# A change to a kernel

A Trainium2 kernel in Tile for eight cores. Each change is traced through the code before it is run; then its result is given, and at the end why.

## The inputs

From the reference program:

~~~python
kernel_name = 'mk_prb_d1_jaxref_r8_a4b6ab'
~~~

The reference program's inputs, by name, type and shape, before any split over the cores:

~~~text
L0_attn_hidden_states: bfloat16 [4, 256, 256]
L0_attn_w_qkv: bfloat16 [256, 8192]
L0_attn_w_z: bfloat16 [256, 4096]
L0_attn_w_b: bfloat16 [256, 32]
L0_attn_w_a: bfloat16 [256, 32]
L0_attn_w_out: bfloat16 [4096, 256]
L0_attn_conv_w: bfloat16 [8192, 4]
L0_attn_dt_bias: bfloat16 [32]
L0_attn_A_log: bfloat16 [32]
L0_attn_norm_weight: bfloat16 [128]
L0_ffn_router_w: bfloat16 [256, 8]
L0_ffn_w1: bfloat16 [8, 256, 1024]
L0_ffn_w2: bfloat16 [8, 512, 256]
L0_ffn_w_gate: bfloat16 [256, 1024]
L0_ffn_w_up: bfloat16 [256, 1024]
L0_ffn_w_down: bfloat16 [1024, 256]
~~~

## The kernel

This version passes the check below.

~~~python
import numpy as np
import ml_dtypes
import concourse.bass as bass
import concourse.tile as tile
from concourse import mybir
from concourse.kernels.custom_comms import mesh
A = mybir.AluOpType
AF = mybir.ActivationFunctionType
BF = mybir.dt.bfloat16
F32 = mybir.dt.float32
CORES = ("core_a", "core_b", "hbm")
def input_shard_spec():
    return {
        "L0_attn_w_z": (None, CORES),
        "L0_attn_w_b": (None, CORES),
        "L0_attn_w_a": (None, CORES),
        "L0_attn_w_out": (CORES, None),
        "L0_attn_dt_bias": (CORES,),
        "L0_attn_A_log": (CORES,),
        "L0_ffn_w1": (CORES, None, None),
        "L0_ffn_w2": (CORES, None, None),
        "L0_ffn_w_gate": (None, CORES),
        "L0_ffn_w_up": (None, CORES),
        "L0_ffn_w_down": (CORES, None),
    }
def bc(ap, axis, n):
    shape = list(ap.shape)
    shape[axis] = n
    return ap.broadcast_to(shape)
def _consts():
    p = np.arange(128)[:, None]
    f = np.arange(128)[None, :]
    ident = (p == f).astype(np.float32)
    sl = (p > f).astype(np.float32)
    u = (p <= f).astype(np.float32)
    neg = np.where(f < p, -30000.0, 0.0)
    nstr = np.where(f > p, -1.0, 0.0)
    c = np.arange(64)[None, :]
    q = p % 64
    ic = (q == c).astype(np.float32)
    bdn = np.where((c > q) & (c // 32 == q // 32), -1.0, 0.0)
    return np.concatenate([ident, sl, u, np.tile(neg, (1, 4)), nstr, ic, bdn], axis=1).astype(ml_dtypes.bfloat16)
def kernel(tc: tile.TileContext, ins: dict, outs: list) -> None:
    nc = tc.nc
    V, S, P, T = nc.vector, nc.scalar, nc.gpsimd, nc.tensor
    out = outs[0]
    g = lambda n: ins["L0_" + n]
    x_in = g("attn_hidden_states")
    groups = [list(range(8))]
    cdram = nc.inline_tensor(_consts(), name="cmasks")
    low_np = (np.arange(8)[None, :] < np.arange(8)[:, None]).astype(ml_dtypes.bfloat16)
    lowdram = nc.inline_tensor(np.ascontiguousarray(low_np), name="lowmask")
    with tc.sbuf_pool(name="sb", bufs=1) as sb, tc.sbuf_pool(name="wk", bufs=2) as wk, \
            tc.psum_pool(name="pa", bufs=2) as pap, tc.psum_pool(name="pg", bufs=4) as pgp, \
            tc.psum_pool(name="pf", bufs=2) as pfp:
        def pa(dtype=F32):
            return pap.tile([128, 512 if dtype == F32 else 1024], dtype, name="pa", tag="pa")
        def pg(dtype=F32):
            return pgp.tile([128, 512 if dtype == F32 else 1024], dtype, name="pg", tag="pg")
        def pf(dtype=F32):
            return pfp.tile([128, 512 if dtype == F32 else 1024], dtype, name="pf", tag="pf")
        turn = [0]
        def evx():
            turn[0] += 1
            return "AADAD"[turn[0] % 5] == "A"
        def evac(e, out, in_):
            (S.copy if e else V.tensor_copy)(out=out, in_=in_)
        act_groups = [[]]
        def grouped(**kw):
            ins_ = S.activation(**kw).ins
            if len(act_groups) > 1:
                for e in act_groups[-2]:
                    tc.add_manual_dep(ins_, e.name, mybir.DependencyInfo(mybir.DependencyClass.NoSync, mybir.DependencyReason.DATA), reason="table order")
            act_groups[-1].append(ins_)
        def expln(**kw):
            grouped(**kw)
        def silu(out, in_):
            grouped(out=out, in_=in_, func=AF.Silu)
        def evacn(e, out, in_):
            if e:
                S.activation(out=out, in_=in_, func=AF.Copy, scale=-1.0)
            else:
                V.tensor_scalar(out=out, in0=in_, scalar1=-1.0, scalar2=None, op0=A.mult)
        kt = lambda ap: ap.rearrange("(k p) c -> p k c", p=128)
        xs = sb.tile([128, 8, 256], BF, name="xs", tag="xs")
        xv = x_in[:, :, :].rearrange("b (h p) d -> p (b h) d", p=128)
        nc.sync.dma_start(out=xs[:, 0:4, :], in_=xv[:, 0:4, :])
        nc.scalar.dma_start(out=xs[:, 4:8, :], in_=xv[:, 4:8, :])
        cm = sb.tile([128, 3 * 128 + 512 + 256], BF, name="cm")
        nc.scalar.dma_start(out=cm[:], in_=cdram[:, :])
        ident, SL, U = cm[:, 0:128], cm[:, 128:256], cm[:, 256:384]
        NEG4, NSTR, IC, BDN = cm[:, 384:896], cm[:, 896:1024], cm[:, 1024:1088], cm[:, 1088:1152]
        wsm = sb.tile([128, 2, 17], BF, name="wsm")
        dtA = sb.tile([128, 2, 4], BF, name="dtA")
        P.dma_start(out=dtA[:, 0, :], in_=bc(g("attn_dt_bias")[:].rearrange("(o c) -> o c", o=1), 0, 128))
        P.dma_start(out=dtA[:, 1, :], in_=bc(g("attn_A_log")[:].rearrange("(o c) -> o c", o=1), 0, 128))
        nc.sync.dma_start(out=wsm[:, :, 9:13], in_=kt(g("attn_w_a")[:, :]))
        nc.sync.dma_start(out=wsm[:, :, 13:17], in_=kt(g("attn_w_b")[:, :]))
        pid = nc.sync.partition_id()
        wqkv, cwd = g("attn_w_qkv"), g("attn_conv_w")
        wqk = sb.tile([128, 2, 2, 256], BF, name="wqk")
        wv_ = sb.tile([128, 2, 512], BF, name="wv_")
        cw = sb.tile([128, 8, 4], BF, name="cw")
        for q in range(2):
            nc.sync.dma_start(out=wqk[:, :, q, :], in_=kt(wqkv[:, bass.ds(pid * 256 + 2048 * q, 256)]))
        for q in range(2):
            nc.sync.dma_start(out=cw[:, 2 * q:2 * q + 2, :], in_=cwd[bass.ds(pid * 256 + 2048 * q, 256), :].rearrange("(t p) j -> p t j", p=128))
        nc.sync.dma_start(out=wsm[:, :, 0:8], in_=kt(g("ffn_router_w")[:, :]))
        nc.sync.dma_start(out=wsm[:, :, 8:9], in_=kt(g("ffn_router_w")[:, bass.ds(pid, 1)]))
        lowm = sb.tile([128, 8], BF, name="lowm")
        nc.sync.dma_start(out=lowm[:], in_=bc(lowdram[bass.ds(pid, 1), :], 0, 128))
        nc.sync.dma_start(out=wv_[:], in_=kt(wqkv[:, bass.ds(pid * 512 + 4096, 512)]))
        nc.sync.dma_start(out=cw[:, 4:8, :], in_=cwd[bass.ds(pid * 512 + 4096, 512), :].rearrange("(t p) j -> p t j", p=128))
        wz = sb.tile([128, 2, 512], BF, name="wz")
        nc.sync.dma_start(out=wz[:], in_=kt(g("attn_w_z")[:, :]))
        w1 = sb.tile([128, 2, 1024], BF, name="w1")
        nc.sync.dma_start(out=w1[:], in_=g("ffn_w1")[0, :, :].rearrange("(k p) c -> p k c", p=128))
        wga, wup = sb.tile([128, 2, 128], BF, name="wga"), sb.tile([128, 2, 128], BF, name="wup")
        nc.sync.dma_start(out=wga[:], in_=kt(g("ffn_w_gate")[:, :]))
        nc.sync.dma_start(out=wup[:], in_=kt(g("ffn_w_up")[:, :]))
        w2 = sb.tile([128, 4, 256], BF, name="w2")
        nc.sync.dma_start(out=w2[:], in_=g("ffn_w2")[0, :, :].rearrange("(k p) c -> p k c", p=128))
        wdn = sb.tile([128, 256], BF, name="wdn")
        nc.sync.dma_start(out=wdn[:], in_=g("ffn_w_down")[:, :])
        wo = sb.tile([128, 4, 256], BF, name="wo")
        nc.sync.dma_start(out=wo[:], in_=kt(g("attn_w_out")[:, :]))
        nw = sb.tile([128, 1], BF, name="nw")
        nc.sync.dma_start(out=nw[:], in_=g("attn_norm_weight")[:].rearrange("(p o) -> p o", o=1))
        xo = sb.tile([128, 2, 128], BF, name="xo")
        nc.sync.dma_start(out=xo[:], in_=x_in[:, :, :].rearrange("(b e) s d -> b s e d", e=2)[bass.ds(pid // 4, 1), bass.ds(((pid // 2) % 2) * 128, 128), :, bass.ds((pid % 2) * 128, 128)].rearrange("b p e d -> (b p) e d"))
        S.preload_act_table_set("natural_log_exp_and_others")
        ones = sb.tile([128, 128], BF, name="ones")
        V.memset(ones[:], 1.0)
        mhalf = sb.tile([128, 16], F32, name="mhalf")
        V.memset(mhalf[:], -0.5)
        phalf = sb.tile([128, 16], F32, name="phalf")
        V.memset(phalf[:], 0.5)
        mx = sb.tile([128, 8, 4, 260], BF, name="mx")
        V.memset(mx[:, :, :, 0:4], 0.0)
        TTF = [sb.tile([128, 4, 4, 128], BF, name=f"TTF{c}") for c in range(2)]
        warm = pa()
        for _ in range(12):
            T.matmul(warm[:].rearrange("p (h i) -> p h i", h=4), lhsT=ones[:], rhs=bc(ones[:].unsqueeze(1), 1, 4), start=True, stop=True)
        st = sb.tile([128, 8, 6], F32, name="st")
        mv = sb.tile([128, 8, 2], F32, name="mv")
        rstd = sb.tile([128, 8], F32, name="rstd")
        nmr = sb.tile([128, 8], F32, name="nmr")
        epsc = sb.tile([128, 1], F32, name="epsc")
        V.memset(epsc[:], 1e-5)
        xn = sb.tile([128, 8, 256], BF, name="xn", tag="xn")
        xrT = sb.tile([128, 2, 1024], BF, name="xrT", tag="xrT")
        xnT = sb.tile([128, 2, 1024], BF, name="xnT")
        for hf in range(2):
            for k in range(2):
                pt = pg(BF)
                for t in range(4):
                    T.transpose(pt[:, t * 128:(t + 1) * 128], xs[:, hf * 4 + t, k * 128:(k + 1) * 128], ident)
                S.copy(out=xrT[:, k, hf * 512:(hf + 1) * 512], in_=pt[:, 0:512])
        for hf in range(2):
            hs = slice(4 * hf, 4 * hf + 4)
            for t in range(4 * hf, 4 * hf + 4):
                V.bn_stats(out=st[:, t, :], in_=xs[:, t, :])
                V.bn_aggr(out=mv[:, t, :], in_=st[:, t, :])
            expln(out=rstd[:, hs], in_=mv[:, hs, 1], func=AF.Ln, bias=epsc[:])
            expln(out=rstd[:, hs], in_=rstd[:, hs], func=AF.Exp, scale=-0.5)
            V.scalar_tensor_tensor(out=nmr[:, hs], in0=mv[:, hs, 0], scalar=-1.0, in1=rstd[:, hs], op0=A.mult, op1=A.mult)
            for t in range(4 * hf, 4 * hf + 4):
                V.tensor_scalar(out=xn[:, t, :], in0=xs[:, t, :], scalar1=rstd[:, t:t + 1], scalar2=nmr[:, t:t + 1], op0=A.mult, op1=A.add)
            for k in range(2):
                pt = pg(BF)
                for t in range(4):
                    T.transpose(pt[:, t * 128:(t + 1) * 128], xn[:, hf * 4 + t, k * 128:(k + 1) * 128], ident)
                evac(k, xnT[:, k, hf * 512:(hf + 1) * 512], pt[:, 0:512])
        ps = pa()
        for t in range(8):
            for k in range(2):
                T.matmul(ps[:, t * 17:(t + 1) * 17], lhsT=xrT[:, k, t * 128:(t + 1) * 128], rhs=wsm[:, k, :], start=(k == 0), stop=(k == 1))
        cs_ps = pa()
        for k in range(2):
            T.matmul(cs_ps[:, 0:17], lhsT=ones[:], rhs=wsm[:, k, :], start=(k == 0), stop=(k == 1))
        cs = sb.tile([128, 17], F32, name="cs")
        V.tensor_copy(out=cs[:], in_=cs_ps[:, 0:17])
        pj = sb.tile([128, 8, 17], F32, name="pj")
        pj2 = sb.tile([128, 8, 17], F32, name="pj2")
        b8 = lambda ap, n: bc(ap.unsqueeze(2), 2, n)
        V.tensor_tensor(out=pj[:], in0=ps[:, 0:136].rearrange("p (t c) -> p t c", c=17), in1=b8(rstd[:], 17), op=A.mult)
        V.tensor_tensor(out=pj2[:], in0=b8(nmr[:], 17), in1=bc(cs[:].unsqueeze(1), 1, 8), op=A.mult)
        V.tensor_tensor(out=pj[:], in0=pj[:], in1=pj2[:], op=A.add)
        def proj(ct, mk=pf, flip=0):
            w = lambda k: wqk[:, k, ct // 2, (ct % 2) * 128:(ct % 2) * 128 + 128] if ct < 4 else wv_[:, k, (ct - 4) * 128:(ct - 3) * 128]
            for hf in range(2):
                pp = mk()
                for k in range(2):
                    T.matmul(pp[:], lhsT=w(k), rhs=xnT[:, k, hf * 512:(hf + 1) * 512], start=(k == 0), stop=(k == 1))
                evac((hf + flip) % 2, mx[:, ct, 2 * hf:2 * hf + 2, 4:260], pp[:].rearrange("p (b t) -> p b t", b=2))
        for c in range(2):
            P.memset(TTF[c][64:128, :, :, 0:64], 0.0)
        dg = sb.tile([128, 8, 4, 64], BF, name="dg", tag="dg")
        for c in range(8):
            P.tensor_tensor(out=dg[:, c, :, :], in0=bc(IC.unsqueeze(1), 1, 4), in1=bc(cw[:, c, :].unsqueeze(2), 2, 64), op=A.mult)
        for ct in (0, 2, 1, 3):
            proj(ct)
        ab = sb.tile([128, 2, 8, 4], F32, name="ab")
        aa = sb.tile([128, 8, 4], F32, name="aa")
        gg = sb.tile([128, 8, 4], F32, name="gg")
        g16 = sb.tile([128, 8, 4], BF, name="g16")
        beta = sb.tile([128, 8, 4], F32, name="beta")
        lnb = sb.tile([128, 8, 4], F32, name="lnb")
        eA = sb.tile([128, 4], F32, name="eA")
        h8 = lambda ap: bc(ap.unsqueeze(1), 1, 8)
        expln(out=eA[:], in_=dtA[:, 1, :], func=AF.Exp)
        V.tensor_tensor(out=aa[:], in0=pj[:, :, 9:13], in1=h8(dtA[:, 0, :]), op=A.add)
        V.scalar_tensor_tensor(out=ab[:, 0], in0=aa[:], scalar=-1.0, in1=aa[:], op0=A.mult, op1=A.max)
        V.tensor_scalar(out=ab[:, 1], in0=pj[:, :, 13:17], scalar1=-80.0, scalar2=None, op0=A.max)
        expln(out=ab[:], in_=ab[:], func=AF.Exp, scale=-1.0)
        V.tensor_scalar(out=beta[:], in0=ab[:, 1], scalar1=1.0, scalar2=None, op0=A.add)
        expln(out=ab[:], in_=ab[:], func=AF.Ln, bias=1.0)
        V.scalar_tensor_tensor(out=gg[:], in0=aa[:], scalar=0.0, in1=ab[:, 0], op0=A.max, op1=A.add)
        V.scalar_tensor_tensor(out=gg[:], in0=gg[:], scalar=-1.0, in1=h8(eA[:]), op0=A.mult, op1=A.mult)
        V.tensor_scalar(out=lnb[:], in0=ab[:, 1], scalar1=-1.0, scalar2=None, op0=A.mult)
        V.tensor_copy(out=g16[:], in_=gg[:])
        V.reciprocal(out=beta[:], in_=beta[:])
        E = sb.tile([128, 8, 4, 128], BF, name="E")
        NA = sb.tile([128, 8, 4, 128], BF, name="NA")
        E21 = sb.tile([128, 4, 2, 4, 128], BF, name="E21")
        LO, HI = slice(0, 64), slice(64, 128)
        hv2 = (LO, HI)
        EB = sb.tile([128, 2, 4, 4, 64], BF, name="EB")
        gUc = [sb.tile([128, 4, 4, 128], BF, name="gU0", tag="sq"), sb.tile([128, 4, 4, 128], BF, name="gU1")]
        gU = lambda t: gUc[t % 2][:, t // 2]
        def decay(t):
            sg = pa()
            T.matmul(sg[:], lhsT=ident, rhs=NEG4, start=True, stop=False)
            T.matmul(sg[:], lhsT=SL, rhs=gU(t).rearrange("p h i -> p (h i)"), start=False, stop=True)
            expln(out=E[:, t], in_=sg[:].rearrange("p (h i) -> p h i", h=4), func=AF.Exp)
        def bscale(t):
            for h in range(4):
                V.tensor_scalar(out=E[:, t, h, :], in0=E[:, t, h, :], scalar1=beta[:, t, h:h + 1], scalar2=None, op0=A.mult)
            for hv in hv2:
                P.tensor_tensor(out=EB[hv, t % 2, t // 2], in0=E[hv, t, :, hv], in1=bc(BDN[hv, :].unsqueeze(1), 1, 4), op=A.mult)
        def decay21(b):
            sg = pa()
            T.matmul(sg[:].rearrange("p (h i) -> p h i", h=4), lhsT=SL, rhs=bc(g16[:, 2 * b, :].unsqueeze(2), 2, 128), start=True, stop=False)
            T.matmul(sg[:], lhsT=ones[:], rhs=gU(2 * b + 1).rearrange("p h i -> p (h i)"), start=False, stop=True)
            expln(out=E21[:, b, 0], in_=sg[:].rearrange("p (h i) -> p h i", h=4), func=AF.Exp)
        for t in (0, 4, 2, 6):
            for h in range(4):
                V.tensor_scalar(out=gU(t)[:, h, :], in0=U, scalar1=gg[:, t, h:h + 1], scalar2=None, op0=A.mult)
            decay(t)
        for t in (0, 4, 2, 6):
            bscale(t)
        for t in (1, 5, 3, 7):
            P.tensor_tensor(out=gU(t), in0=bc(U.unsqueeze(1), 1, 4), in1=bc(g16[:, t, :].unsqueeze(2), 2, 128), op=A.mult)
        for t in (1, 5, 3, 7):
            decay(t)
            decay21(t // 2)
        rw = sb.tile([128, 8], BF, name="rw")
        m8 = sb.tile([128, 8, 8], F32, name="m8")
        for t in range(8):
            V.max(out=m8[:, t, :], in_=pj[:, t, 0:8])
        d2 = sb.tile([128, 8, 2], F32, name="d2")
        V.tensor_tensor(out=d2[:, :, 0], in0=m8[:, :, 1], in1=m8[:, :, 0], op=A.subtract)
        V.tensor_tensor(out=d2[:, :, 1], in0=pj[:, :, 8], in1=m8[:, :, 0], op=A.subtract)
        expln(out=d2[:], in_=d2[:], func=AF.Exp)
        for t in (1, 5, 3, 7):
            bscale(t)
        act_groups.append([])
        KQ = sb.tile([128, 2, 2, 2, 512], BF, name="KQ", tag="KQ")
        sq = sb.tile([128, 2, 2, 2, 512], BF, name="sq", tag="sq")
        def conv_kq(kh, kq):
                ct = (1 - kq) * 2 + kh
                pc = [pg(), pg()]
                for j in range(4):
                    for a in range(2):
                        for th in range(2):
                            T.matmul(pc[a][hv2[th], :].rearrange("p (b t) -> p b t", b=2), lhsT=dg[hv2[a], ct, j, :], rhs=mx[hv2[a], ct, 2 * th:2 * th + 2, 1 + j:257 + j], start=(j == 0), stop=(j == 3), tile_position=(64 * a, 64 * th))
                for a in range(2):
                    silu(out=KQ[:, kh, kq, a, :], in_=pc[a][:])
                V.tensor_tensor(out=sq[:, kh, kq], in0=KQ[:, kh, kq], in1=KQ[:, kh, kq], op=A.mult)
        with tc.high_priority(offset=120):
            for kh in range(2):
                for kq in range(2):
                    conv_kq(kh, kq)
        pss = [pg(), pg()]
        for kh in range(2):
            for kq in range(2):
                for bl in range(2):
                    for c in range(2):
                        col = ((bl * 2 + c) * 2 + kh) * 2 + kq
                        o = bl * 256 + c * 128
                        for a in range(2):
                            for th in range(2):
                                T.matmul(pss[th][:, col:col + 1], lhsT=sq[hv2[th], kh, kq, a, o:o + 128], rhs=ones[hv2[th], 0:1], start=(a == 0), stop=(a == 1), tile_position=(64 * th, 0))
        ssq = sb.tile([128, 4, 2, 2, 2], F32, name="ssq")
        for th in range(2):
            V.tensor_scalar(out=ssq[:, 2 * th:2 * th + 2].rearrange("p b c k q -> p (b c k q)"), in0=pss[th][:, 0:16], scalar1=1e-6, scalar2=None, op0=A.add)
        rk2 = sb.tile([128, 4, 2, 2], F32, name="rk2")
        V.reciprocal(out=rk2[:], in_=ssq[:, :, :, :, 0])
        rki = sb.tile([128, 4, 2, 2], F32, name="rki")
        P.tensor_tensor(out=rki[:], in0=ssq[:, :, :, :, 0], in1=phalf[:].rearrange("p (b c k) -> p b c k", b=4, c=2), op=A.pow)
        rqc = sb.tile([128, 4, 2, 2], F32, name="rqc")
        G1 = sb.tile([128, 4, 2, 2, 256], BF, name="G1")
        G2 = sb.tile([128, 4, 2, 2, 128], BF, name="G2")
        XTA = [sb.tile([128, 4, 2, 2, 64], BF, name=f"XTA{c}") for c in range(2)]
        def gscale(e, out, in_, sc):
            if e:
                S.activation(out=out, in_=in_, func=AF.Copy, scale=sc)
            else:
                V.tensor_scalar(out=out, in0=in_, scalar1=sc, scalar2=None, op0=A.mult)
        def gram(bl, c):
            n = 256 if c == 0 else 128
            G = G1 if c == 0 else G2
            o = bl * 256 + c * 128
            for kh in range(2):
                pp = [pg(), pg()]
                pv = [p_[:, 0:2 * n].rearrange("p (q t) -> p q t", q=2) for p_ in pp]
                for a in range(2):
                    for th in range(2):
                        T.matmul(pv[th], lhsT=KQ[hv2[th], kh, 0, a, o:o + 128], rhs=KQ[hv2[th], kh, :, a, o:o + n], start=(a == 0), stop=(a == 1), tile_position=(64 * th, 0))
                for th in range(2):
                    b = 2 * th + bl
                    gscale((kh + th) % 2, G[:, b, kh], pv[th], rk2[:, b, c, kh:kh + 1])
            for b in (bl, bl + 2):
                t = 2 * b + c
                for hv in hv2:
                    V.tensor_tensor(out=XTA[c][hv, b], in0=bc(G[hv, b, :, 0:1, hv], 2, 2), in1=EB[hv, c, b].rearrange("p (s m) j -> p s m j", s=2), op=A.mult)
        km = lambda ap: ap.rearrange("p (k m) i -> p k m i", k=2)
        def np_(t):
            b, c = t // 2, t % 2
            for q, dst in ((0, NA), (1, E)):
                src = G1[:, b, :, q, 0:128] if c == 0 else G2[:, b, :, q, :]
                P.tensor_tensor(out=km(dst[:, t]), in0=bc(src.unsqueeze(2), 2, 2), in1=km(E[:, t]), op=A.mult)
        def np21(b):
            for h in range(4):
                V.tensor_scalar(out=E21[:, b, 0, h, :], in0=E21[:, b, 0, h, :], scalar1=beta[:, 2 * b, h:h + 1], scalar2=None, op0=A.mult)
            for q in (1, 0):
                P.tensor_tensor(out=km(E21[:, b, q]), in0=bc(G1[:, b, :, q:q + 1, 128:256], 2, 2), in1=km(E21[:, b, 0]), op=A.mult)
        for bl in range(2):
            gram(bl, 0)
        vv = sb.tile([128, 8, 4, 128], BF, name="vv")
        vs = vv
        zs = sb.tile([128, 8, 512], BF, name="zs")
        act = sb.tile([128, 5, 1024], BF, name="act")
        xnR = sb.tile([128, 2, 1024], BF, name="xnR")
        def vconv(b):
            pc = [pf(), pf()]
            for c in range(2):
                for h in range(4):
                    o = (c * 4 + h) * 64
                    for j in range(4):
                        for a in range(2):
                            T.matmul(pc[a][:, o:o + 64], lhsT=mx[hv2[a], 4 + h, b, c * 128 + 1 + j:c * 128 + 129 + j], rhs=dg[hv2[a], 4 + h, j, :], start=(j == 0), stop=(j == 3), tile_position=(64 * a, 0))
            for a in range(2):
                silu(out=vv[:, 2 * b:2 * b + 2, :, 64 * a:64 * a + 64], in_=pc[a][:].rearrange("p (c h x) -> p c h x", c=2, h=4))
            for t in (2 * b, 2 * b + 1):
                for kh in range(2):
                    V.tensor_scalar(out=vs[:, t, 2 * kh:2 * kh + 2, :], in0=vv[:, t, 2 * kh:2 * kh + 2, :], scalar1=rki[:, t // 2, t % 2, kh:kh + 1], scalar2=None, op0=A.mult)
        def zproj(t):
            pz = pf()
            for k in range(2):
                T.matmul(pz[:], lhsT=xnT[:, k, t * 128:(t + 1) * 128], rhs=wz[:, k, :], start=(k == 0), stop=(k == 1))
            silu(out=zs[:, t, :], in_=pz[:])
        def glu(i, hf, mk):
            tk = slice(hf * 512, hf * 512 + 512)
            pgt = mk()
            for k in range(2):
                lw = w1[:, k, i * 128:(i + 1) * 128] if i < 4 else wga[:, k, :]
                T.matmul(pgt[:], lhsT=lw, rhs=xnT[:, k, tk], start=(k == 0), stop=(k == 1))
            sgl = wk.tile([128, 512], BF, name="sgl", tag="sgl")
            silu(out=sgl[:], in_=pgt[:])
            pu = mk()
            for k in range(2):
                lw = w1[:, k, 512 + i * 128:512 + (i + 1) * 128] if i < 4 else wup[:, k, :]
                T.matmul(pu[:], lhsT=lw, rhs=(xnR if i < 4 else xnT)[:, k, tk], start=(k == 0), stop=(k == 1))
            V.tensor_tensor(out=act[:, i, tk], in0=pu[:], in1=sgl[:], op=A.mult)
        def route():
            rt1 = sb.tile([128, 8, 8], F32, name="rt1")
            rt2 = sb.tile([128, 8, 8], F32, name="rt2")
            own = bc(pj[:, :, 8:9], 2, 8)
            V.tensor_tensor(out=rt1[:], in0=pj[:, :, 0:8], in1=own, op=A.is_equal)
            V.tensor_tensor(out=rt1[:], in0=rt1[:], in1=h8(lowm[:]), op=A.mult)
            V.tensor_tensor(out=rt2[:], in0=pj[:, :, 0:8], in1=own, op=A.is_gt)
            V.tensor_tensor(out=rt1[:], in0=rt1[:], in1=rt2[:], op=A.add)
            rank = sb.tile([128, 8], F32, name="rank")
            V.tensor_reduce(out=rank[:], in_=rt1[:], axis=mybir.AxisListType.X, op=A.add)
            den = sb.tile([128, 8], F32, name="den")
            V.tensor_scalar(out=den[:], in0=d2[:, :, 0], scalar1=1.0, scalar2=None, op0=A.add)
            V.reciprocal(out=den[:], in_=den[:])
            V.scalar_tensor_tensor(out=rank[:], in0=rank[:], scalar=1.5, in1=d2[:, :, 1], op0=A.is_lt, op1=A.mult)
            V.tensor_tensor(out=rw[:], in0=rank[:], in1=den[:], op=A.mult)
            rwb = sb.tile([128, 1024], BF, name="rwb")
            for hf in range(2):
                pw = pf()
                for t in range(4):
                    T.matmul(pw[:, t * 128:(t + 1) * 128], lhsT=bc(rw[:, 4 * hf + t:4 * hf + t + 1], 1, 128), rhs=ident, start=True, stop=True)
                S.copy(out=rwb[:, hf * 512:(hf + 1) * 512], in_=pw[:])
                for k in range(2):
                    P.tensor_tensor(out=xnR[:, k, hf * 512:(hf + 1) * 512], in0=xnT[:, k, hf * 512:(hf + 1) * 512], in1=rwb[:, hf * 512:(hf + 1) * 512], op=A.mult)
        wos = sb.tile([128, 4, 256], BF, name="wos")
        nwf = sb.tile([128, 1], F32, name="nwf")
        def prep():
            V.tensor_scalar(out=rqc[:], in0=ssq[:, :, :, :, 1], scalar1=1.28e-4, scalar2=None, op0=A.mult)
            V.tensor_copy(out=nwf[:], in_=nw[:])
            V.tensor_scalar(out=wos[:], in0=wo[:], scalar1=nwf[:, 0:1], scalar2=None, op0=A.mult)
        def lv0(c, p, st_):
            B0 = st_["B0"]
            for r in range(2):
                ps_ = pg()
                pv = ps_[:].rearrange("p (b m x) -> p b m x", b=2, m=2)
                for bi in range(2):
                    b = p + 2 * bi
                    for i in range(2):
                        tp = (64 * r, 64 * i)
                        T.matmul(pv[hv2[i], bi, :, 0:64], lhsT=IC[hv2[r], :], rhs=XTA[c][hv2[r], b, i, :, :], start=True, stop=True, tile_position=tp)
                        for m in range(2):
                            T.matmul(pv[hv2[i], bi, m, 64:128], lhsT=XTA[c][hv2[r], b, i, m, :], rhs=IC[hv2[r], :], start=True, stop=True, tile_position=tp)
                evac(evx(), B0[:, p::2, r], pv)
        def lv1(c, b, st_):
            B0, A1 = st_["B0"], st_["A1"]
            for r in range(2):
                ps_ = pg()
                pv = ps_[:, 0:384].rearrange("p (m x) -> p m x", m=2)
                for i in range(2):
                    tp = (64 * r, 64 * i)
                    T.matmul(pv[hv2[i], :, 64:128], lhsT=IC[hv2[r], :], rhs=B0[hv2[r], b, i, :, 0:64], start=True, stop=True, tile_position=tp, skip_group_check=True)
                    T.matmul(pv[hv2[i], :, 64:128], lhsT=IC[hv2[r], :], rhs=bc(IC[hv2[r], :].unsqueeze(1), 1, 2), start=False, stop=True, tile_position=tp, skip_group_check=True)
                    for m in range(2):
                        Xb, XTb = B0[hv2[r], b, i, m, 64:128], B0[hv2[r], b, i, m, 0:64]
                        T.matmul(pv[hv2[i], m, 0:64], lhsT=Xb, rhs=XTb, start=True, stop=True, tile_position=tp, skip_group_check=True)
                        T.matmul(pv[hv2[i], m, 128:192], lhsT=XTb, rhs=Xb, start=True, stop=True, tile_position=tp, skip_group_check=True)
                evac(evx(), A1[:, b, r], pv)
        def lvg(c, b, src, dst):
            for r in range(2):
                ps_ = pg()
                pv = ps_[:, 0:384].rearrange("p (m x) -> p m x", m=2)
                for i in range(2):
                    tp = (64 * r, 64 * i)
                    for m in range(2):
                        s_ = src[hv2[r], b, i, m, :]
                        T.matmul(pv[hv2[i], m, 0:128], lhsT=s_[:, 128:192], rhs=s_[:, 0:128], start=True, stop=True, tile_position=tp, skip_group_check=True)
                        T.matmul(pv[hv2[i], m, 128:192], lhsT=s_[:, 0:64], rhs=s_[:, 128:192], start=True, stop=True, tile_position=tp, skip_group_check=True)
                    T.matmul(pv[hv2[i], :, 64:128], lhsT=IC[hv2[r], :], rhs=src[hv2[r], b, i, :, 64:128], start=False, stop=True, tile_position=tp, skip_group_check=True)
                evac(evx(), dst[:, b, r], pv)
        def lv4(c, p, st_):
            A3, B4 = st_["A3"], st_["B4"]
            for r in range(2):
                ps_ = pg()
                pv = ps_[:].rearrange("p (b m x) -> p b m x", b=2, m=2)
                for bi in range(2):
                    b = p + 2 * bi
                    for i in range(2):
                        tp = (64 * r, 64 * i)
                        for m in range(2):
                            s_ = A3[hv2[r], b, i, m, :]
                            T.matmul(pv[hv2[i], bi, m, 0:64], lhsT=s_[:, 128:192], rhs=s_[:, 64:128], start=True, stop=True, tile_position=tp, skip_group_check=True)
                            T.matmul(pv[hv2[i], bi, m, 64:128], lhsT=s_[:, 0:64], rhs=s_[:, 128:192], start=True, stop=True, tile_position=tp, skip_group_check=True)
                        T.matmul(pv[hv2[i], bi, :, 0:64], lhsT=IC[hv2[r], :], rhs=A3[hv2[r], b, i, :, 64:128], start=False, stop=True, tile_position=tp, skip_group_check=True)
                        T.matmul(pv[hv2[i], bi, :, 64:128], lhsT=IC[hv2[r], :], rhs=bc(IC[hv2[r], :].unsqueeze(1), 1, 2), start=False, stop=True, tile_position=tp, skip_group_check=True)
                evac(evx(), B4[:, p::2, r], pv)
        def lv5(c, p, st_):
            B4, TS = st_["B4"], st_["TS"]
            for r in range(2):
                ps_ = pg()
                pv = ps_[:].rearrange("p (b m x) -> p b m x", b=2, m=2)
                for bi in range(2):
                    b = p + 2 * bi
                    for i in range(2):
                        tp = (64 * r, 64 * i)
                        for m in range(2):
                            tt, xi = B4[hv2[r], b, i, m, 0:64], B4[hv2[r], b, i, m, 64:128]
                            T.matmul(pv[hv2[i], bi, m, 0:64], lhsT=xi, rhs=tt, start=True, stop=True, tile_position=tp)
                            T.matmul(pv[hv2[i], bi, m, 64:128], lhsT=tt, rhs=xi, start=True, stop=True, tile_position=tp)
                bs, hs = slice(p, 4, 2), slice(2 * r, 2 * r + 2)
                e_ = evx()
                evac(e_, TS[:, bs, hs, :], pv[:, :, :, 64:128])
                evac(e_, TTF[c][LO, bs, hs, 0:64], pv[LO, :, :, 0:64])
                evac(e_, TTF[c][HI, bs, hs, 64:128], pv[HI, :, :, 0:64])
        def mrg1(c, p, st_):
            TS, W = st_["TS"], st_["W"]
            bs = slice(p, 4, 2)
            for a in range(2):
                r0, r1 = slice(64 * a, 64 * a + 32), slice(64 * a + 32, 64 * a + 64)
                ps_ = pg()
                pv = ps_[:, 0:256].rearrange("p (b h x) -> p b h x", b=2, h=4)
                for bi in range(2):
                    for h in range(4):
                        b = p + 2 * bi
                        T.matmul(pv[r1, bi, h, :], lhsT=NA[r0, 2 * b + c, h, r1], rhs=TS[r0, b, h, 0:32], start=True, stop=True, tile_position=(64 * a, 64 * a + 32))
                evacn(a, W[r1, bs], pv[r1])
        def mrg2(c, p, st_):
            TS, W = st_["TS"], st_["W"]
            bs = slice(p, 4, 2)
            for a in range(2):
                r0, r1 = slice(64 * a, 64 * a + 32), slice(64 * a + 32, 64 * a + 64)
                ps_ = pg()
                pv = ps_[:, 0:256].rearrange("p (b h x) -> p b h x", b=2, h=4)
                if a == 0:
                    ps3 = pg()
                    pv3 = ps3[:, 0:256].rearrange("p (b h x) -> p b h x", b=2, h=4)
                for bi in range(2):
                    for h in range(4):
                        b = p + 2 * bi
                        if a == 0:
                            T.matmul(pv3[r1, bi, h, :], lhsT=TTF[c][r1, b, h, r1], rhs=W[r1, b, h, :], start=True, stop=True, tile_position=(32, 32))
                        T.matmul(pv[r0, bi, h, :], lhsT=W[r1, b, h, :], rhs=TTF[c][r1, b, h, r1], start=True, stop=True, tile_position=(64 * a + 32, 64 * a))
                if a == 0:
                    evac(1, TS[r1, bs, :, 0:32], pv3[r1])
                evac(0, TTF[c][r0, bs, :, r1], pv[r0])
        def mrg3(c, p, st_):
            TS, W6 = st_["TS"], st_["W6"]
            ps_ = pg()
            pv = ps_[:].rearrange("p (b h x) -> p b h x", b=2, h=4)
            for bi in range(2):
                for h in range(4):
                    b = p + 2 * bi
                    T.matmul(pv[HI, bi, h, :], lhsT=NA[LO, 2 * b + c, h, HI], rhs=TS[LO, b, h, :], start=True, stop=True, tile_position=(0, 64))
            evacn(p, W6[HI, p::2], pv[HI])
        def mrg4(c, p, st_):
            W6 = st_["W6"]
            ps_ = pg()
            pv = ps_[:].rearrange("p (b h x) -> p b h x", b=2, h=4)
            for bi in range(2):
                for h in range(4):
                    b = p + 2 * bi
                    T.matmul(pv[LO, bi, h, :], lhsT=W6[HI, b, h, :], rhs=TTF[c][HI, b, h, HI], start=True, stop=True, tile_position=(64, 0))
            evac(1 - p, TTF[c][LO, p::2, :, HI], pv[LO])
        def wave_tiles(c):
            mk = lambda n, sh: sb.tile([128, 4] + sh, BF, name=f"{n}_{c}", tag="sq" if n == "A1" else n)
            return {"B0": mk("B0", [2, 2, 128]), "A1": mk("A1", [2, 2, 192]), "B2": mk("B2", [2, 2, 192]), "A3": mk("A3", [2, 2, 192]),
                    "B4": mk("B4", [2, 2, 128]), "TS": mk("TS", [4, 64]), "W": mk("W", [4, 32]), "W6": mk("W6", [4, 64])}
        def levels(c, st_):
            for p in range(2):
                lv0(c, p, st_)
            for b in (0, 2, 1, 3):
                lv1(c, b, st_)
            for b in (0, 2, 1, 3):
                lvg(c, b, st_["A1"], st_["B2"])
            for b in (0, 2, 1, 3):
                lvg(c, b, st_["B2"], st_["A3"])
            for f in (lv4, lv5):
                for p in range(2):
                    f(c, p, st_)
        def merges(c, st_):
            for f in (mrg1, mrg2, mrg3, mrg4):
                for p in range(2):
                    f(c, p, st_)
        part = sb.tile([128, 2, 4, 256], BF, name="part", tag="xrT")
        Y = sb.tile([128, 8, 4, 128], BF, name="Y", tag="KQ")
        R1 = sb.tile([128, 4, 4, 128], BF, name="R1")
        po_, rr_, og_ = {}, {}, {}
        def ysolve(t, mk):
            b, c = t // 2, t % 2
            py = mk()
            rhs = vs[:, t] if c == 0 else R1[:, b]
            for h in range(4):
                T.matmul(py[:, h * 128:(h + 1) * 128], lhsT=TTF[c][:, b, h, :], rhs=rhs[:, h, :], start=True, stop=True)
            evac(b % 2, Y[:, t].rearrange("p h c -> p (h c)"), py[:])
        def cross(b, mk):
            px = mk()
            for h in range(4):
                T.matmul(px[:, h * 128:(h + 1) * 128], lhsT=E21[:, b, 0, h, :], rhs=Y[:, 2 * b, h, :], start=True, stop=True)
            V.tensor_tensor(out=R1[:, b].rearrange("p h c -> p (h c)"), in0=vs[:, 2 * b + 1].rearrange("p h c -> p (h c)"), in1=px[:], op=A.subtract)
        def ocalc(t, mk):
            b, c = t // 2, t % 2
            po = mk()
            po_[t] = po
            for h in range(4):
                hs = slice(h * 128, (h + 1) * 128)
                T.matmul(po[:, hs], lhsT=E[:, t, h, :], rhs=Y[:, t, h, :], start=True, stop=(c == 0))
                if c == 1:
                    T.matmul(po[:, hs], lhsT=E21[:, b, 1, h, :], rhs=Y[:, 2 * b, h, :], start=False, stop=True)
            ss = wk.tile([128, 4], F32, name="ss", tag="ss", bufs=4)
            junk = wk.tile([128, 128], BF, name="junk", tag="junk")
            for h in range(4):
                S.activation(out=junk[:], in_=po[:, h * 128:(h + 1) * 128], func=AF.Square, accum_out=ss[:, h:h + 1])
            rr = wk.tile([128, 2, 2], F32, name="rr", tag="rr", bufs=4)
            V.scalar_tensor_tensor(out=rr[:], in0=ss[:].rearrange("p (k h) -> p k h", k=2), scalar=1.0 / 128, in1=bc(rqc[:, b, c, :].unsqueeze(2), 2, 2), op0=A.mult, op1=A.add)
            r = wk.tile([128, 4], F32, name="r", tag="r", bufs=4)
            P.tensor_tensor(out=r[:], in0=rr[:].rearrange("p k h -> p (k h)"), in1=mhalf[:, 0:4], op=A.pow)
            rr_[t] = r
        def ogate(t):
            og = zs[:, t, :]
            for h in range(4):
                hs = slice(h * 128, (h + 1) * 128)
                V.scalar_tensor_tensor(out=og[:, hs], in0=po_[t][:, hs], scalar=rr_[t][:, h:h + 1], in1=zs[:, t, hs], op0=A.mult, op1=A.mult)
            og_[t] = og
        def oproj(t, mk, mk2):
            pt = mk(BF)
            for h in range(4):
                T.transpose(pt[:, h * 128:(h + 1) * 128], og_[t][:, h * 128:(h + 1) * 128], ident)
            oT = wk.tile([128, 512], BF, name="oT", tag="oT", bufs=2)
            S.copy(out=oT[:], in_=pt[:, 0:512])
            tk = slice(t * 128, (t + 1) * 128)
            pr = mk2()
            for i in range(5):
                T.matmul(pr[:, 0:256], lhsT=act[:, i, tk], rhs=w2[:, i, :] if i < 4 else wdn[:], start=(i == 0), stop=False)
            for h in range(4):
                T.matmul(pr[:, 0:256], lhsT=oT[:, h * 128:(h + 1) * 128], rhs=wos[:, h, :], start=False, stop=(h == 3))
            evac(t % 2, part[:, t // 2 % 2, t // 4 * 2 + t % 2, :], pr[:, 0:256])
        def exchange(e):
            parts = sb.tile([128, 8, 128], BF, name=f"parts{e}")
            every = sb.tile([128, 8, 128], BF, name=f"every{e}")
            fin = sb.tile([128, 128], BF, name=f"fin{e}")
            mesh.tile_mesh_alltoall_device(tc, parts[:], part[:, e].rearrange("p t (s c) -> p (t s) c", s=2), "R p S c -> S p R c", replica_groups=groups)
            pq = pa()
            T.matmul(pq[:, 0:128], lhsT=ident, rhs=xo[:, e, :], start=True, stop=False)
            for r in range(8):
                T.matmul(pq[:, 0:128], lhsT=ident, rhs=parts[:, r, :], start=False, stop=(r == 7))
            V.tensor_copy(out=fin[:], in_=pq[:, 0:128])
            mesh.tile_mesh_allgather_device(tc, every[:], fin[:], "R p c -> S p R c", replica_groups=groups)
            for b2 in range(2):
                (nc.scalar if e and b2 else nc.sync).dma_start(out=out[2 * b2 + e, :, :].rearrange("(c p) d -> p c d", p=128), in_=every[:, 4 * b2:4 * b2 + 4].rearrange("p (c s) x -> p c (s x)", s=2))
        st0 = wave_tiles(0)
        levels(0, st0)
        for t in (0, 4, 2, 6):
            np_(t)
        merges(0, st0)
        for bl in range(2):
            gram(bl, 1)
        st1 = wave_tiles(1)
        levels(1, st1)
        for t in (1, 5, 3, 7):
            np_(t)
        merges(1, st1)
        for h in range(4):
            proj(4 + h, pf, h)
        route()
        prep()
        def solve(b):
            ysolve(2 * b, pg)
            np21(b)
            cross(b, pg)
            ysolve(2 * b + 1, pg)
            for t in (2 * b, 2 * b + 1):
                ocalc(t, pg)
                ogate(t)
        for b in (0, 2, 1, 3):
            vconv(b)
            for t in (2 * b, 2 * b + 1):
                zproj(t)
        for b in (0, 2, 1, 3):
            solve(b)
        for i in (4, 0, 1, 2, 3):
            for hf in range(2):
                glu(i, hf, pf)
        for e in range(2):
            for t in (2 * e, 2 * e + 1, 2 * e + 4, 2 * e + 5):
                oproj(t, pa, pf)
            exchange(e)
~~~

## The check

Each version is built for the chip and then run in the instruction-level simulator with its race detector on. The run must end, and the outputs must be finite and agree with the reference within bounds. A version can fail by a data race, a semaphore race, a deadlock, NaN or inf, wrong values, a read of memory that it has not written, or a refusal by the build. The simulator fills memory that was never written with NaN and refuses most reads of bytes that still belong to an earlier tile. Tile gives a tile its slot at its first write; tiles of one tag take their slots in the order in which the code first writes them, while other ready work may be reordered; a deadlock over slots is found when the kernel is built.

## Change 1, to the kernel above

~~~diff
--- before.py
+++ after.py
@@ -226,7 +226,7 @@
         LO, HI = slice(0, 64), slice(64, 128)
         hv2 = (LO, HI)
         EB = sb.tile([128, 2, 4, 4, 64], BF, name="EB")
-        gUc = [sb.tile([128, 4, 4, 128], BF, name="gU0", tag="sq"), sb.tile([128, 4, 4, 128], BF, name="gU1")]
+        gUc = [sb.tile([128, 4, 4, 128], BF, name="gU0", tag="xs"), sb.tile([128, 4, 4, 128], BF, name="gU1", tag="xn")]
         gU = lambda t: gUc[t % 2][:, t // 2]
         def decay(t):
             sg = pa()
@@ -243,27 +243,6 @@
             T.matmul(sg[:].rearrange("p (h i) -> p h i", h=4), lhsT=SL, rhs=bc(g16[:, 2 * b, :].unsqueeze(2), 2, 128), start=True, stop=False)
             T.matmul(sg[:], lhsT=ones[:], rhs=gU(2 * b + 1).rearrange("p h i -> p (h i)"), start=False, stop=True)
             expln(out=E21[:, b, 0], in_=sg[:].rearrange("p (h i) -> p h i", h=4), func=AF.Exp)
-        for t in (0, 4, 2, 6):
-            for h in range(4):
-                V.tensor_scalar(out=gU(t)[:, h, :], in0=U, scalar1=gg[:, t, h:h + 1], scalar2=None, op0=A.mult)
-            decay(t)
-        for t in (0, 4, 2, 6):
-            bscale(t)
-        for t in (1, 5, 3, 7):
-            P.tensor_tensor(out=gU(t), in0=bc(U.unsqueeze(1), 1, 4), in1=bc(g16[:, t, :].unsqueeze(2), 2, 128), op=A.mult)
-        for t in (1, 5, 3, 7):
-            decay(t)
-            decay21(t // 2)
-        rw = sb.tile([128, 8], BF, name="rw")
-        m8 = sb.tile([128, 8, 8], F32, name="m8")
-        for t in range(8):
-            V.max(out=m8[:, t, :], in_=pj[:, t, 0:8])
-        d2 = sb.tile([128, 8, 2], F32, name="d2")
-        V.tensor_tensor(out=d2[:, :, 0], in0=m8[:, :, 1], in1=m8[:, :, 0], op=A.subtract)
-        V.tensor_tensor(out=d2[:, :, 1], in0=pj[:, :, 8], in1=m8[:, :, 0], op=A.subtract)
-        expln(out=d2[:], in_=d2[:], func=AF.Exp)
-        for t in (1, 5, 3, 7):
-            bscale(t)
         act_groups.append([])
         KQ = sb.tile([128, 2, 2, 2, 512], BF, name="KQ", tag="KQ")
         sq = sb.tile([128, 2, 2, 2, 512], BF, name="sq", tag="sq")
@@ -299,6 +278,29 @@
         rki = sb.tile([128, 4, 2, 2], F32, name="rki")
         P.tensor_tensor(out=rki[:], in0=ssq[:, :, :, :, 0], in1=phalf[:].rearrange("p (b c k) -> p b c k", b=4, c=2), op=A.pow)
         rqc = sb.tile([128, 4, 2, 2], F32, name="rqc")
+        for t in (1, 5, 3, 7):
+            P.tensor_tensor(out=gU(t), in0=bc(U.unsqueeze(1), 1, 4), in1=bc(g16[:, t, :].unsqueeze(2), 2, 128), op=A.mult)
+        act_groups.append([])
+        for t in (0, 4, 2, 6):
+            for h in range(4):
+                V.tensor_scalar(out=gU(t)[:, h, :], in0=U, scalar1=gg[:, t, h:h + 1], scalar2=None, op0=A.mult)
+            decay(t)
+        for t in (0, 4, 2, 6):
+            bscale(t)
+        for t in (1, 5, 3, 7):
+            decay(t)
+            decay21(t // 2)
+        rw = sb.tile([128, 8], BF, name="rw")
+        m8 = sb.tile([128, 8, 8], F32, name="m8")
+        for t in range(8):
+            V.max(out=m8[:, t, :], in_=pj[:, t, 0:8])
+        d2 = sb.tile([128, 8, 2], F32, name="d2")
+        V.tensor_tensor(out=d2[:, :, 0], in0=m8[:, :, 1], in1=m8[:, :, 0], op=A.subtract)
+        V.tensor_tensor(out=d2[:, :, 1], in0=pj[:, :, 8], in1=m8[:, :, 0], op=A.subtract)
+        expln(out=d2[:], in_=d2[:], func=AF.Exp)
+        for t in (1, 5, 3, 7):
+            bscale(t)
+        act_groups.append([])
         G1 = sb.tile([128, 4, 2, 2, 256], BF, name="G1")
         G2 = sb.tile([128, 4, 2, 2, 128], BF, name="G2")
         XTA = [sb.tile([128, 4, 2, 2, 64], BF, name=f"XTA{c}") for c in range(2)]
@@ -329,14 +331,15 @@
             b, c = t // 2, t % 2
             for q, dst in ((0, NA), (1, E)):
                 src = G1[:, b, :, q, 0:128] if c == 0 else G2[:, b, :, q, :]
-                P.tensor_tensor(out=km(dst[:, t]), in0=bc(src.unsqueeze(2), 2, 2), in1=km(E[:, t]), op=A.mult)
+                (V if q else P).tensor_tensor(out=km(dst[:, t]), in0=bc(src.unsqueeze(2), 2, 2), in1=km(E[:, t]), op=A.mult)
         def np21(b):
             for h in range(4):
                 V.tensor_scalar(out=E21[:, b, 0, h, :], in0=E21[:, b, 0, h, :], scalar1=beta[:, 2 * b, h:h + 1], scalar2=None, op0=A.mult)
             for q in (1, 0):
                 P.tensor_tensor(out=km(E21[:, b, q]), in0=bc(G1[:, b, :, q:q + 1, 128:256], 2, 2), in1=km(E21[:, b, 0]), op=A.mult)
-        for bl in range(2):
-            gram(bl, 0)
+        for c in range(2):
+            for bl in range(2):
+                gram(bl, c)
         vv = sb.tile([128, 8, 4, 128], BF, name="vv")
         vs = vv
         zs = sb.tile([128, 8, 512], BF, name="zs")
@@ -528,22 +531,11 @@
             mk = lambda n, sh: sb.tile([128, 4] + sh, BF, name=f"{n}_{c}", tag="sq" if n == "A1" else n)
             return {"B0": mk("B0", [2, 2, 128]), "A1": mk("A1", [2, 2, 192]), "B2": mk("B2", [2, 2, 192]), "A3": mk("A3", [2, 2, 192]),
                     "B4": mk("B4", [2, 2, 128]), "TS": mk("TS", [4, 64]), "W": mk("W", [4, 32]), "W6": mk("W6", [4, 64])}
-        def levels(c, st_):
-            for p in range(2):
-                lv0(c, p, st_)
-            for b in (0, 2, 1, 3):
-                lv1(c, b, st_)
-            for b in (0, 2, 1, 3):
-                lvg(c, b, st_["A1"], st_["B2"])
-            for b in (0, 2, 1, 3):
-                lvg(c, b, st_["B2"], st_["A3"])
-            for f in (lv4, lv5):
-                for p in range(2):
-                    f(c, p, st_)
-        def merges(c, st_):
-            for f in (mrg1, mrg2, mrg3, mrg4):
-                for p in range(2):
-                    f(c, p, st_)
+        def each(f, c, *a):
+            return lambda: [f(c, b, *a) for b in ((0, 2, 1, 3) if f in (lv1, lvg) else (0, 1))]
+        def stages(c, st_):
+            return [each(lv0, c, st_), each(lv1, c, st_), each(lvg, c, st_["A1"], st_["B2"]), each(lvg, c, st_["B2"], st_["A3"])] + \
+                [each(f, c, st_) for f in (lv4, lv5, mrg1, mrg2, mrg3, mrg4)]
         part = sb.tile([128, 2, 4, 256], BF, name="part", tag="xrT")
         Y = sb.tile([128, 8, 4, 128], BF, name="Y", tag="KQ")
         R1 = sb.tile([128, 4, 4, 128], BF, name="R1")
@@ -610,18 +602,15 @@
             mesh.tile_mesh_allgather_device(tc, every[:], fin[:], "R p c -> S p R c", replica_groups=groups)
             for b2 in range(2):
                 (nc.scalar if e and b2 else nc.sync).dma_start(out=out[2 * b2 + e, :, :].rearrange("(c p) d -> p c d", p=128), in_=every[:, 4 * b2:4 * b2 + 4].rearrange("p (c s) x -> p c (s x)", s=2))
-        st0 = wave_tiles(0)
-        levels(0, st0)
-        for t in (0, 4, 2, 6):
+        sg0 = stages(0, wave_tiles(0))
+        sg1 = stages(1, wave_tiles(1))
+        for t in (0, 4, 2, 6, 1, 5, 3, 7):
             np_(t)
-        merges(0, st0)
-        for bl in range(2):
-            gram(bl, 1)
-        st1 = wave_tiles(1)
-        levels(1, st1)
-        for t in (1, 5, 3, 7):
-            np_(t)
-        merges(1, st1)
+        for i in range(len(sg0) + 1):
+            if i < len(sg0):
+                sg0[i]()
+            if i:
+                sg1[i - 1]()
         for h in range(4):
             proj(4 + h, pf, h)
         route()
~~~

### Trace

**Step 1. The hunks in order.**
- `gUc`: gU0 moves from tag "sq" to "xs"; gU1 moves from a tag of its own to "xn".
- The decay, bscale, m8 and d2 block leaves its place before `KQ` and returns after `rqc`. The Pool writes of odd gU come first, and the block is bracketed by two new `act_groups.append([])`.
- `np_`: the q=1 multiply moves from Pool to Vector.
- `gram(bl, 1)` joins `gram(bl, 0)`, ahead of the waves.
- `levels` and `merges` become `each` and `stages`, lists of ten closures.
- The driver runs both waves interleaved, one stage apart. This touches tags B0, A1 ("sq"), B2, A3, B4, TS, W, W6 and PSUM tag "pg" (4 slots).

**Step 2. gU0 in "xs", gU1 in "xn".** xs is 8*256*2 = 4096 bytes per partition and gU is 4*4*128*2 = 4096, so neither slot grows. "sq" keeps its maximum of 2*2*2*512*2 = 8192 from `sq`. Who still reads xs when gU0 is first written? Its readers are the first transposes, `bn_stats`, and the `tensor_scalar` that makes xn. The readers of xn are the second transposes. None of them needs gU. gU0 needs `gg`, which needs `rstd`, which comes from those same xs reads, so the release arrives without a cycle. Separate gU0 and gU1 tiles also remain distinct for `t % 2`. Closed.

**Step 3. The moved block.** Does anything read E, EB, E21, d2 or rw before its new position? EB is first read in `gram` by `in1=EB[hv, c, b]`, after the block. E is first read outside the block in `np_`. d2 and rw are read in `route`. `decay21(t // 2)` reads `gU(2 * b + 1)`, written by the Pool loop at the head of the moved code, and `decay(t)` for odd t reads the same. beta and gg are still made earlier. Every reader has its writer above it.

Could the activation edges form a cycle? The groups are now: Ln/Exp statistics; the eight conv silus; the decay Exps and d2 Exp; the later silus. Each group waits only on the preceding one. The conv silus need mx and dg: of the activation results mx needs only the statistics, and dg needs none. The decay Exps need gU and PSUM "pa", whose earlier holders (`warm`, `ps`, `cs_ps`) do not wait on a later group. No edge points back.

**Step 4. `np_` on Vector.** For q=0 Pool writes NA[:, t] from E[:, t]; for q=1 Vector writes E[:, t] in place from G and E. Can Vector overwrite E before Pool has read it? The Pool access is traced first, so Tile records the write-after-read and puts a semaphore on it. All operands are in SBUF and start at partition 0, so the Vector instruction's two SBUF inputs share a quadrant. `bscale` also reads E for EB earlier in the trace, so EB sees the unmultiplied E. Legal and ordered.

**Step 5. `gram` for c=1 early.** It reads KQ, rk2 and EB[:, 1], and writes G2 and XTA[1]. EB for odd t is written by the last `bscale` loop of the moved block (`EB[hv, t % 2, t // 2]`). Its pg tiles are drained by `gscale`, which waits on rk2 only. Y takes the KQ slot later, once these matmuls are done. Nothing is left open here.

**Step 6. Stage indices.** `stages` gives 0 lv0, 1 lv1, 2 lvg(A1→B2), 3 lvg(B2→A3), 4 lv4, 5 lv5, 6 mrg1, 7 mrg2, 8 mrg3, 9 mrg4. Trip i issues `sg0[i]()` and then `sg1[i - 1]()`. Trip 0 runs only wave 0's lv0; trip 10 runs only wave 1's mrg4. `each` captures f, c and a through arguments, so there is no late-binding fault. lv1 and lvg get b in (0, 2, 1, 3), the others p in (0, 1), as before.

**Step 7. Slots shared by the two waves.** `mk` names tiles `f"{n}_{c}"` but tags them `n` ("sq" for A1). Pool sb has `bufs=1`, so wave 1's tile needs wave 0's tile released. Is each wave 0 tile finished before wave 1's first write?
- B0: last read at stage 1, trip 1; wave 1 first writes at trip 1, afterwards. Fits.
- A1: last read at stage 2, trip 2; wave 1's lv1 writes at trip 2, afterwards. Fits.
- B2: last read at trip 3; wave 1 writes at trip 3, afterwards. Fits.
- A3: trip 4 and trip 4. Fits.
- B4: trip 5 and trip 5. Fits.
- W: mrg1 writes at trip 6, mrg2 reads at trip 7; wave 1's mrg1 is at trip 7, afterwards. Fits.
- W6: mrg3 at trip 8, mrg4 at trip 9; wave 1's mrg3 at trip 9, afterwards. Fits.
- TS: lv5 writes at trip 5. mrg1 reads at trip 6, mrg2 writes `TS[r1, bs, :, 0:32]` at trip 7, and mrg3 reads `rhs=TS[LO, b, h, :]` at trip 8. Wave 1's lv5 is `sg1[5]`, issued at trip 6.

So TS_1 is first written two trips before TS_0's last reader. A lag of one stage covers a tile that lives one stage, and TS lives three.

**Step 8. Can reordering rescue TS?** The slot of TS_1 waits for TS_0's release, which waits for mrg3 of wave 0. Mrg2 and mrg3 of wave 0 do not read TS_1, so delaying the TS_1 write could suffice if they had everything else. What else do they need? PSUM tag "pg", with `bufs=4`, first written in code order.

At trip 6, mrg1 of wave 0 uses four pg tiles, drained by `evacn` into W_0, which is free to proceed. Then lv5 of wave 1 takes `ps_ = pg()` for p=0,1 and r=0,1: exactly four tiles. Each is drained by `evac(e_, TS[:, bs, hs, :], pv[:, :, :, 64:128])` and two TTF copies. All four TS copies target TS_1, so none of the four pg tiles can be released.

At trip 7, mrg2 of wave 0 opens with `ps_ = pg()`, and further `ps3 = pg()`. These come after the four lv5 tiles in the tag's order, and all four slots are held.

The ring is: lv5 wave 1 copy → TS slot → release of TS_0 → mrg3 wave 0 → mrg2 wave 0 (it writes TS_0 and the W6 inputs' source) → pg slot → lv5 wave 1 copy. Code order on the tag forbids mrg2's pg tile from going first, so the ring closes on any schedule.

**Step 9. Weighing.** Steps 2 to 5 leave neither an uninitialised read nor a refused operand. The certain fault is the TS slot against the four pg slots. It concerns slots, so it should be met when the kernel is built, ahead of any race or value question. The forecast is a deadlock reported by the build at wave 1's lv5 write of TS_1.

Verdict before the run: it deadlocks (chance of passing: 4 in 100).

### Result

The version deadlocked.

~~~text
concourse.bass_interp.DeadlockException: Deadlock detected!
Tile TS_1_755 (needed by I-1839, InstTensorCopy from kernel.py::67) is waiting for a slot of tag 'TS' of pool 'sb' (bufs=1); all of that tag's slots are held by TS_0_747.
Tile pg_1903 (needed by I-1904, InstMatmult from kernel.py::507) is waiting for a slot of tag 'pg' (without tag= or offset=, a tile's tag is its name) of pool 'pg' (bufs=4); all of that tag's slots are held by pg_1822, pg_1842, pg_1862, pg_1882.
Tile pf_2924 (needed by I-2925, InstMatmult from kernel.py::588) is waiting for a slot of tag 'pf' (without tag= or offset=, a tile's tag is its name) of pool 'pf' (bufs=2); all of that tag's slots are held by pf_2888, pf_2906.
If the tiles on a line above must be live at the same time, raise bufs= for their tag or give some of them another tag.
Core 0, ins I-1840, InstTensorCopy from kernel.py::67 deadlocked waiting for instruction I-1839, InstTensorCopy from kernel.py::67 to start in instruction I-1840
Core 0, ins I-1841, InstTensorCopy from kernel.py::67 deadlocked waiting for instruction I-1839, InstTensorCopy from kernel.py::67 to start in instruction I-1841
Core 0, ins I-1900, InstTensorCopy from kernel.py::67 deadlocked waiting for instruction I-1
~~~

## Trying a fix

Steps 7 and 8 found this: TS_1_755 waits for TS_0_747, while lv5's pg_1822, pg_1842, pg_1862 and pg_1882 block mrg2's pg_1903. The pf_2924 line follows from that in oproj. Each wave needs its own TS slot; four more pg slots exceed PSUM's eight banks.

~~~diff
--- before.py
+++ after.py
@@ -529,5 +529,5 @@
             evac(1 - p, TTF[c][LO, p::2, :, HI], pv[LO])
         def wave_tiles(c):
-            mk = lambda n, sh: sb.tile([128, 4] + sh, BF, name=f"{n}_{c}", tag="sq" if n == "A1" else n)
+            mk = lambda n, sh: sb.tile([128, 4] + sh, BF, name=f"{n}_{c}", tag={"A1": "sq", "TS": f"TS_{c}"}.get(n, n))
             return {"B0": mk("B0", [2, 2, 128]), "A1": mk("A1", [2, 2, 192]), "B2": mk("B2", [2, 2, 192]), "A3": mk("A3", [2, 2, 192]),
                     "B4": mk("B4", [2, 2, 128]), "TS": mk("TS", [4, 64]), "W": mk("W", [4, 32]), "W6": mk("W6", [4, 64])}
~~~

With two TS tags, wave 1's lv5 copies need no release from wave 0, so its four pg tiles drain and mrg2 proceeds. The new slot costs 4*4*64*2 = 2048 bytes per partition, within the 4096 freed when gU1 moved to "xn". The other shared wave tags hand over within one trip, last read before next write. The remaining risk is a fault in the moved decay block or the activation order, hidden by this stop. Chance of passing: 88 in 100.

The patched version passed the check.

The pass confirms that two `TS` slots break the ring, with `pg` left at `bufs=4`; the patched version was not run on a chip. The patch cures the fault and adds no order. It gives up no part of the change, only 2048 bytes per partition. The moved decay block, the Vector multiply and the early `gram` passed together; no run tested any of them alone. The code shows no other shared wave tag to mend.

## Why change 1 failed

The rule is stated under "The check": a tile takes its slot at its first write, and tiles of one tag do so in code order. It binds both tags of the ring, `TS` in pool `sb` with `bufs=1` and `pg` with `bufs=4`. Before the change, wave 1's `lv5` was issued only after `merges(0, st0)`, so wave 0's `mrg3` came ahead of the first write of wave 1's `TS` tile.

On a chip. The build stops while the instructions are being ordered, so no program exists and nothing reaches a chip.

The trace in hindsight. The forecast was right. Step 7 found the lifetime mismatch and step 8 closed the ring through the four `pg` tiles; these deciding steps hold. Recounted: trips 6 and 8 for TS, four tiles each for `mrg1` and `lv5`, 4096 bytes for xs and for gU, 8192 for sq. The patched version keeps the moved decay block, the xs and xn slots, the Vector multiply and the early `gram`, so its pass agrees with steps 2 to 6 and with the other tag handovers of step 7.

To carry over. When two waves are interleaved with a stage lag and share single-slot tags, compare each tile's first write and last read, in stages, with the lag. Where a tile outlives it, check whether the stalled wave holds every slot of another tag, here `pg`, that the older wave needs to reach its last read.
